# A change to a kernel

A Trainium2 kernel in Tile. Each change is traced through the code before it is run; then its result is given, and at the end why.

## The inputs

From the reference program:

~~~python
kernel_name = 'mk_perceiver_d4_seqx_r4_ac1f24'
~~~

The reference program's inputs, by name, type and shape:

~~~text
x: float32 [16, 64, 256]
ctx_768: float32 [16, 1024, 192]
mask_BxS2_bk0: bool [16, 1024]
L0_xattn_Wq: float32 [256, 256]
L0_xattn_Wk: float32 [256, 192]
L0_xattn_Wv: float32 [256, 192]
L0_xattn_Wo: float32 [256, 256]
L0_attn_ln_w: float32 [256]
L0_attn_ln_b: float32 [256]
L0_attn_in_proj_w: float32 [1288, 256]
L0_attn_conv_w: float32 [768, 4]
L0_attn_conv_b: float32 [768]
L0_attn_dt_bias: float32 [8]
L0_attn_A_log: float32 [8]
L0_attn_D: float32 [8]
L0_attn_norm_w: float32 [512]
L0_attn_out_proj_w: float32 [256, 512]
L0_ffn_gate_w: float32 [8, 256]
L0_ffn_up_w: float32 [8, 256, 256]
L0_ffn_up_b: float32 [8, 256]
L0_ffn_down_w: float32 [8, 256, 256]
L0_ffn_down_b: float32 [8, 256]
L0_ffn_sh_up_w: float32 [256, 256]
L0_ffn_sh_up_b: float32 [256]
L0_ffn_sh_down_w: float32 [256, 256]
L0_ffn_sh_down_b: float32 [256]
L1_xattn_Wq: float32 [256, 512]
L1_xattn_Wk: float32 [192, 512]
L1_xattn_Wv: float32 [192, 512]
L1_xattn_Wo: float32 [512, 256]
L1_xattn_bo: float32 [256]
L1_attn_norm_w: float32 [256]
L1_attn_in_proj_w: float32 [1024, 256]
L1_attn_in_proj_b: float32 [1024]
L1_attn_conv_w: float32 [512, 512, 4]
L1_attn_conv_b: float32 [512]
L1_attn_out_proj_w: float32 [256, 512]
L1_attn_out_proj_b: float32 [256]
L1_attn_A_log: float32 [512, 16]
L1_attn_D_param: float32 [512]
L1_attn_dt: float32 [512]
L1_attn_B_param: float32 [512, 16]
L1_attn_C_param: float32 [512, 16]
L1_ffn_gate_w: float32 [8, 256]
L1_ffn_w1: float32 [8, 256, 1024]
L1_ffn_b1: float32 [8, 1024]
L1_ffn_w2: float32 [8, 1024, 256]
L1_ffn_b2: float32 [8, 256]
L2_xattn_Wq: float32 [256, 512]
L2_xattn_Wk: float32 [192, 512]
L2_xattn_Wv: float32 [192, 512]
L2_xattn_Wo: float32 [512, 256]
L2_xattn_bo: float32 [256]
L2_attn_in_proj_w: float32 [1024, 256]
L2_attn_conv_w: float32 [512, 1, 4]
L2_attn_conv_b: float32 [512]
L2_attn_x_proj_w: float32 [48, 512]
L2_attn_dt_proj_w: float32 [512, 16]
L2_attn_dt_proj_b: float32 [512]
L2_attn_A_log: float32 [512, 16]
L2_attn_D: float32 [512]
L2_attn_norm_w: float32 [512]
L2_attn_out_proj_w: float32 [256, 512]
L2_ffn_gate_w: float32 [8, 256]
L2_ffn_correction_bias: float32 [8]
L2_ffn_Wg: float32 [8, 256, 128]
L2_ffn_Wu: float32 [8, 256, 128]
L2_ffn_Wd: float32 [8, 128, 256]
L2_ffn_Wg_s: float32 [256, 128]
L2_ffn_Wu_s: float32 [256, 128]
L2_ffn_Wd_s: float32 [128, 256]
L3_xattn_ln_x_g: float32 [192]
L3_xattn_ln_x_b: float32 [192]
L3_xattn_ln_l_g: float32 [256]
L3_xattn_ln_l_b: float32 [256]
L3_xattn_qn_g: float32 [64]
L3_xattn_kn_g: float32 [64]
L3_xattn_Wq: float32 [256, 256]
L3_xattn_Wkv: float32 [512, 192]
L3_xattn_Wlkv: float32 [512, 256]
L3_xattn_Wo: float32 [256, 256]
L3_xattn_bo: float32 [256]
L3_attn_Wq: float32 [256, 256]
L3_attn_Wk: float32 [256, 256]
L3_attn_Wv: float32 [256, 256]
L3_attn_Wo: float32 [256, 256]
L3_ffn_wg: float32 [256, 8]
L3_ffn_w1: float32 [8, 256, 1024]
L3_ffn_b1: float32 [8, 1024]
L3_ffn_w2: float32 [8, 1024, 256]
L3_ffn_b2: float32 [8, 256]
~~~

## The kernel

This version passes the check below. Parts that the changes do not touch are left out, as marked.

~~~python
from contextlib import ExitStack
import concourse.bass as bass
import concourse.tile as tile
from concourse import bass_utils, mybir
from concourse._compat import with_exitstack
from concourse.masks import make_identity
F32 = mybir.dt.float32
U8 = mybir.dt.uint8
AF = mybir.ActivationFunctionType
ALU = mybir.AluOpType
AX = mybir.AxisListType
PSUM = bass.MemoryType.PSUM
P = 128
B, TQ, D = 16, 64, 256
N = B * TQ
NT = N // P
S, C = 1024, 192
C1 = C - P
NKC = S // P
class Table:
    def __init__(self, *entries):
        self.at, self.n = {}, 0
        for name, width in entries:
            self.at[name] = (self.n, self.n + width)
            self.n += width
# ... lines 26 to 34 left out
    ("L3_xattn_ln_x_g", 2), ("L3_xattn_ln_x_b", 2), ("L3_xattn_ln_l_g", 2), ("L3_xattn_ln_l_b", 2),
    ("L3_xattn_qn_g", 1), ("L3_xattn_kn_g", 1),
    ("L3_ffn_b1", 64),
)
ROWS = Table(
    ("L0_ffn_sh_down_b", D), ("L1_xattn_bo", D), ("L1_attn_out_proj_b", D), ("L2_xattn_bo", D), ("L3_xattn_bo", D)
)
BCS = Table(("L0_attn_dt_bias", 8), ("L0_attn_A_log", 8), ("L0_attn_D", 8), ("L2_ffn_correction_bias", 8))
def bc(ap, axis, n):
    ap = ap.unsqueeze(axis)
# ... lines 45 to 50 stand in the diff
        self.set_order(False)
        nc = self.nc
        self.const = ctx.enter_context(tc.tile_pool(name="const", bufs=1))
        self.resid = ctx.enter_context(tc.tile_pool(name="resid", bufs=1))
        self.wpool = ctx.enter_context(tc.tile_pool(name="w", bufs=5))
        self.small = ctx.enter_context(tc.tile_pool(name="small", bufs=2))
        self.ident = self.const.tile([P, P], F32, name="ident")
        make_identity(nc, self.ident)
        self.ones = self.const.tile([P, P], F32, name="ones")
        nc.vector.memset(self.ones, 1.0)
        self.mhalf = self.const.tile([P, 64], F32, name="mhalf")
        nc.vector.memset(self.mhalf, -0.5)
        self.pcol = self.const.tile([P, COLS.n], F32, name="pcol")
        nc.scalar.dma_start(out=self.pcol, in_=a["pcol"])
        self.prow = self.const.tile([1, ROWS.n], F32, name="prow")
        nc.scalar.dma_start(out=self.prow, in_=a["prow"])
        self.pbc = self.const.tile([P, BCS.n], F32, name="pbc")
        nc.scalar.dma_start(out=self.pbc, in_=a["pbc"].to_broadcast([P, BCS.n]))
        self.downb = self.const.tile([8, 3, D], F32, name="downb")
        nc.scalar.dma_start(out=self.downb, in_=a["downb"])
        self.make_masks()
        self.X = self.resid.tile([P, NT, D], F32, name="X")
        self.xn = self.resid.tile([P, NT, D], F32, name="xn")
        self.xnT = self.resid.tile([P, 2, N], F32, name="xnT")
        self.rctx = self.resid.tile([P, B, NKC], F32, name="rctx")
# ... lines 76 to 98 left out
    def col(self, name, i=0, n=1, p=P):
        lo, hi = COLS.at[name]
        return self.pcol[:p, lo + i : lo + i + n]
    def cols(self, name):
        lo, hi = COLS.at[name]
        return self.pcol[:, lo:hi]
    def row(self, name):
        lo, hi = ROWS.at[name]
        return self.prow[:, lo:hi]
    def bcast(self, name):
        lo, hi = BCS.at[name]
        return self.pbc[:, lo:hi]
    def w(self, src, shape, name):
# ... lines 112 to 125 stand in the diff
        self.in_order(self.nc.tensor.transpose(out, in_, self.ident))
    def copy(self, i, out, in_):
        if i % 2 == 0:
            self.nc.vector.tensor_copy(out, in_)
        else:
            self.nc.scalar.copy(out, in_)
    def rsqrt(self, out, in_, scale, eps, n):
        nc = self.nc
        t = self.small.tile([P, 64], F32, tag="rs", name="rs")
# ... lines 135 to 141 stand in the diff
        rs = self.small.tile([P, NT], F32, tag="rstd", name="rstd")
# ... lines 143 to 149 stand in the diff
            )
    def to_T(self, dst, src, pool, tag, w=None, b=None):
        for g in range(2):
            for c in range(2):
                ps = pool.tile([P, 512], F32, tag=tag, name="psT")
                for k in range(4):
                    self.nc.tensor.transpose(
                        ps[:, k * P : (k + 1) * P], src[:, 4 * g + k, c * P : (c + 1) * P], self.ident
                    )
                out = dst[:, c, g * 512 : (g + 1) * 512]
                if w is None:
                    self.copy(c, out, ps)
                elif b is None:
                    self.nc.vector.tensor_scalar(out, ps, self.col(w, c), None, ALU.mult)
                else:
                    self.nc.vector.tensor_scalar(out, ps, self.col(w, c), self.col(b, c), ALU.mult, ALU.add)
    def xattn_pools(self, es, L):
        tc = self.tc
        return (
            es.enter_context(tc.tile_pool(name=f"{L}one", bufs=1)),
            es.enter_context(tc.tile_pool(name=f"{L}two", bufs=2)),
            es.enter_context(tc.tile_pool(name=f"{L}thr", bufs=3)),
            es.enter_context(tc.tile_pool(name=f"{L}ps_s", bufs=2, space=PSUM)),
            es.enter_context(tc.tile_pool(name=f"{L}ps_t", bufs=2, space=PSUM)),
            es.enter_context(tc.tile_pool(name=f"{L}ps_o", bufs=1, space=PSUM)),
        )
    def load_ctxT(self, pool, b):
        cT = pool.tile([P, S + 512], F32, tag="cT", name="cT")
        self.nc.sync.dma_start(out=cT, in_=self.a["ctxT"][b])
        return cT[:, :S], cT[:, S:]
    def ctx_sigma(self, b, cx):
        nc = self.nc
        st = self.small.tile([P, NKC, 6], F32, tag="st", name="st")
        mv = self.small.tile([P, NKC, 2], F32, tag="mv", name="mv")
        for j in range(NKC):
            nc.vector.bn_stats(st[:, j, :], cx[:, j, :])
            nc.vector.bn_aggr(mv[:, j, :], st[:, j, :])
        self.rsqrt(self.rctx[:, b, :], mv[:, :, 1], 1.0, 1e-5, NKC)
    def scores_exp(self, ps, pr, sm):
        nc = self.nc
        nm = self.small.tile([P, 1], F32, tag="nm", name="nm", bufs=4)
        nc.vector.tensor_reduce(nm, ps, AX.X, ALU.max, negate=True)
        nc.scalar.activation(pr, ps, AF.Exp, bias=nm, accum_out=sm)
    def transpose_keys(self, dst, pr, pool):
        for jh in range(2):
            pt = pool.tile([P, 512], F32, tag="t", name="pst")
            for j in range(4):
                jj = jh * 4 + j
                self.tr(pt[:, j * P : (j + 1) * P], pr[:, jj * P : (jj + 1) * P])
            self.copy(jh, dst[:, jh * 4 : jh * 4 + 4, :], pt.rearrange("p (j q) -> p j q", q=P))
    def xattn_direct(self, L):
        nc, tc, a = self.nc, self.tc, self.a
        H = 16
        wq = self.w(a[f"{L}_Wq"].rearrange("(k p) n -> p k n", p=P), [P, 2, D], "wq")
# ... lines 204 to 206 left out
        with ExitStack() as es:
            one = es.enter_context(tc.tile_pool(name=f"{L}one", bufs=1))
            two = es.enter_context(tc.tile_pool(name=f"{L}two", bufs=2))
            thr = es.enter_context(tc.tile_pool(name=f"{L}thr", bufs=3))
            ps_s = es.enter_context(tc.tile_pool(name=f"{L}ps_s", bufs=2, space=PSUM))
            ps_t = es.enter_context(tc.tile_pool(name=f"{L}ps_t", bufs=3, space=PSUM))
            ps_o = es.enter_context(tc.tile_pool(name=f"{L}ps_o", bufs=1, space=PSUM))
            own = one.tile([P, 2], F32, name="own")
            nc.vector.tensor_reduce(
                own, self.ident.rearrange("p (g h d) -> p h g d", h=2, d=16), AX.XY, ALU.add
# ... lines 217 to 219 left out
            nc.gpsimd.tensor_tensor(eye2, self.ident[:, :TQ], self.ident[:, TQ:], ALU.add)
            spread = one.tile([P, 2, P], F32, name="spread")
            nc.gpsimd.memset(spread, 0.0)
            for e in range(2):
                for h in range(2):
                    c0 = 32 * (2 * e + h)
                    nc.gpsimd.memset(spread[64 * h : 64 * h + 64, e, c0 : c0 + 32], 1.0)
            vs = []
            for i in range(2):
                v = one.tile([P, NKC, H, 32], F32, name=f"v{i}")
                nc.gpsimd.memset(v, 0.0)
                vs.append(v)
            self.layernorm(self.xn, self.X)
            self.to_T(self.xnT, self.xn, ps_t, "t")
            qb = one.tile([P, 2, B, 2, TQ], F32, name="qb")
            for g in range(2):
                for m in range(2):
                    ps = ps_t.tile([P, 512], F32, tag="t", name="psq")
                    for k in range(2):
                        self.mm(
                            ps, wq[:, k, m * P : (m + 1) * P], self.xnT[:, k, g * 512 : (g + 1) * 512], k == 0, k == 1
                        )
                    src = ps.rearrange("p (b q) -> p b q", q=TQ)
                    bs = slice(g * 8, g * 8 + 8)
                    nc.vector.tensor_scalar(qb[:, m, bs, 0, :], src, own[:, 0:1], None, ALU.mult)
                    nc.scalar.mul(qb[:, m, bs, 1, :], src, own[:, 1:2])
            ctxs, kTs, sums, os_ = {}, {}, {}, {}
            both = ps_o.tile([P, 2, 4, TQ], F32, name="o")
            def project(b, piece):
                if piece == 0:
                    ctxs[b] = self.load_ctxT(two, b)
                    kTs[b] = two.tile([P, 2, S], F32, tag="kT", name="kT")
                c0, c1 = ctxs[b]
                ps = [ps_t.tile([P, 512], F32, tag="t", name="psp") for _ in range(2)]
                if piece < 2:
                    ms = slice(piece * P, (piece + 1) * P)
                    for n in range(2):
                        self.mm(ps[n], wk[:, 0, ms], c0[:, n * 512 : (n + 1) * 512], True, False)
                    for n in range(2):
                        rows = slice(n * 64, (n + 1) * 64)
                        self.mm(ps[n], wk[rows, 1, ms], c1[rows, :], False, True)
                    for n in range(2):
                        nc.scalar.copy(kTs[b][:, piece, n * 512 : (n + 1) * 512], ps[n])
                else:
                    jh = piece - 2
                    v = vs[b % 2]
                    for n in range(2):
                        for i in range(2):
                            j = 4 * n + 2 * jh + i
                            self.mm(ps[n][:, i * D : (i + 1) * D], c0[:, j * P : (j + 1) * P], wv[:, 0, :], i == 0, False)
                    for i in range(2):
                        for n in range(2):
                            rows, jj = slice(n * 64, (n + 1) * 64), 2 * jh + i
                            self.mm(
                                ps[n][:, i * D : (i + 1) * D],
                                c1[rows, jj * P : (jj + 1) * P],
                                wv[rows, 1, :],
                                False,
                                i == 1,
                            )
                    for n in range(2):
                        j = 4 * n + 2 * jh
                        nc.vector.tensor_copy(
                            v[:, j : j + 2, :, :16], ps[n].rearrange("p (i h d) -> p i h d", i=2, d=16)
                        )
# ... lines 285 to 294 left out
            def exps(b, c, e, ps):
                if b not in sums:
                    sums[b] = two.tile([P, 2, 4], F32, tag="sums", name="sums")
                pr = thr.tile([P, S], F32, tag="pr", name="pr", bufs=4)
# ... lines 299 to 311 left out
            def divide(b):
                ri = two.tile([P, 2, 4], F32, tag="ri", name="ri")
                nc.vector.reciprocal(ri, sums[b])
                rd = two.tile([P, 2, 4, TQ], F32, tag="rd", name="rd")
                nc.gpsimd.tensor_tensor(
                    rd.rearrange("p e c q -> p (e c) q"),
                    bc(eye2, 1, 8),
                    bc(ri.rearrange("p e c -> p (e c)"), 2, TQ),
                    ALU.mult,
                )
                pb = ps_t.tile([P, 512], F32, tag="t", name="pb")
                for e in range(2):
                    self.mm(pb[:, : 4 * TQ], spread[:, e, :], rd[:, e], e == 0, e == 1)
                rb = two.tile([P, 4, TQ], F32, tag="rb", name="rb")
                nc.scalar.copy(rb, pb[:, : 4 * TQ].rearrange("p (c q) -> p c q", q=TQ))
                if b % 2 == 0:
                    os_[b // 2] = two.tile([P, 4, 2, TQ], F32, tag="oT", name="oT")
                nc.vector.tensor_tensor(os_[b // 2][:, :, b % 2, :], both[:, b % 2], rb, ALU.mult)
# ... lines 330 to 340 left out
            last = None
            for i, (b, c) in enumerate(steps):
# ... lines 343 to 346 left out
                pT = thr.tile([P, NKC, 2, P], F32, tag="pT", name="pT")
# ... lines 348 to 360 left out
                prs, last = nxt, (b, c, pT)
# ... lines 362 to 365 left out
    def xattn_folded(self, L):
        nc, tc, a = self.nc, self.tc, self.a
        H, DK = 8, 64
        wq = self.w(a[f"{L}_Wq"].rearrange("(k p) n -> p k n", p=P), [P, 2, 512], "wq")
# ... lines 370 to 374 left out
        with ExitStack() as es:
            one = es.enter_context(tc.tile_pool(name=f"{L}one", bufs=1))
            two = es.enter_context(tc.tile_pool(name=f"{L}two", bufs=2))
            thr = es.enter_context(tc.tile_pool(name=f"{L}thr", bufs=3))
            ps_s = es.enter_context(tc.tile_pool(name=f"{L}ps_s", bufs=2, space=PSUM))
            ps_t = es.enter_context(tc.tile_pool(name=f"{L}ps_t", bufs=2, space=PSUM))
# ... lines 381 to 384 left out
            qws, ctxs, cxs, sums, pTs, outs, ocs = {}, {}, {}, {}, {}, {}, {}
            def queries(g, m):
                if m == 0:
                    qws[g] = two.tile([P, 2, G, H, TQ], F32, tag="qw", name="qw", bufs=1)
                tok = slice(g * T, (g + 1) * T)
# ... lines 390 to 406 left out
            def load(b):
# ... lines 408 to 412 left out
                pTs[b] = two.tile([P, NKC, 512], F32, tag="pT", name="pT")
                sums[b] = two.tile([P, 4], F32, tag="sums", name="sums")
            def scores(b, r):
# ... lines 416 to 427 left out
                pr = thr.tile([P, S], F32, tag="pr", name="pr")
# ... lines 429 to 439 left out
            def diag(b):
                ri = two.tile([P, 4], F32, tag="ri", name="ri")
                nc.vector.reciprocal(ri, sums[b])
                rd = one.tile([P, 4, P], F32, tag="rd", name="rd")
                nc.gpsimd.tensor_tensor(rd, bc(self.ident, 1, 4), bc(ri, 2, P), ALU.mult)
                return rd
            def divide(b, rd):
                pb = ps_t.tile([P, 512], F32, tag="t", name="pb")
                self.mm(pb, self.ones, rd)
                rb = one.tile([P, 512], F32, tag="rb", name="rb")
                nc.scalar.copy(rb, pb)
                if b % G2 == 0:
                    ocs[b // G2] = one.tile([P, 2, H, T2], F32, tag="oc", name="oc")
                ts = slice(b % G2 * TQ, (b % G2 + 1) * TQ)
                for i, o in enumerate(outs[b]):
                    nc.vector.tensor_tensor(
                        ocs[b // G2][:, i, :, ts],
                        o.rearrange("p (h q) -> p h q", q=TQ),
                        rb.rearrange("p (h q) -> p h q", q=TQ),
                        ALU.mult,
                    )
            def output(g2):
                oc = ocs[g2]
                oT = one.tile([P, 4, T2], F32, tag="oT", name="oT")
# ... lines 464 to 487 left out
            pr = scores(0, 0)
# ... lines 489 to 512 left out
        nm = self.small.tile([P, 1], F32, tag="nm", name="nm", bufs=4)
        sm = self.small.tile([P, 1], F32, tag="sm", name="sm", bufs=4)
        ri = self.small.tile([P, 1], F32, tag="ri", name="ri", bufs=4)
        nc.vector.tensor_reduce(nm, ps, AX.X, ALU.max, negate=True)
        nc.scalar.activation(out, ps, AF.Exp, bias=nm, accum_out=sm)
        nc.vector.reciprocal(ri, sm)
        nc.vector.tensor_scalar(out, out, ri, None, ALU.mult)
    def mamba2(self):
        nc, tc, a = self.nc, self.tc, self.a
        L = "L0_attn"
        HD, NH = 64, 8
        w_in = a[f"{L}_in_proj_wT"].rearrange("(k p) n -> p k n", p=P)
        wx = self.w(w_in[:, :, 512:1280], [P, 2, 768], "wx")
# ... lines 526 to 528 left out
        with ExitStack() as es:
# ... lines 530 to 575 left out
            for t in range(NT):
# ... lines 577 to 591 left out
                m = two.tile([P, NH, P], F32, tag="mm", name="m")
# ... lines 593 to 608 left out
                sq = self.small.tile([P, 1], F32, tag="sq", name="sq")
                nc.scalar.activation(z, y, AF.Square, accum_out=sq)
                rs = self.small.tile([P, 1], F32, tag="rsy", name="rsy")
                self.rsqrt(rs, sq, 1.0 / 512, 1e-5, 1)
                pt = mid.tile([P, 512], F32, tag="m", name="pt")
# ... lines 614 to 619 left out
                po = mid.tile([P, 512], F32, tag="m", name="po")
# ... lines 621 to 633 left out
        nc.scalar.activation(l, l, AF.Exp, scale=-1.0)
# ... lines 635 to 647 left out
    def mamba_conv(self):
        nc, tc, a = self.nc, self.tc, self.a
        L = "L1_attn"
# ... lines 651 to 653 left out
        with ExitStack() as es:
# ... lines 655 to 690 left out
            sq = one.tile([P, NT], F32, name="sq")
            rs = one.tile([P, NT], F32, name="rs1")
# ... lines 693 to 744 left out
    def out_proj(self, oT, wo, pool, bias=None, rs=None):
# ... lines 746 to 758 left out
    def mamba1(self):
        nc, tc, a = self.nc, self.tc, self.a
        L = "L2_attn"
        NS, Q, TK, G = 16, 4, 256, 4
        w_in = self.w(a[f"{L}_in_proj_wT"].rearrange("(k p) n -> p k n", p=P), [P, 2, 1024], "w_in")
        wx = self.w(a[f"{L}_x_proj_wT"].rearrange("(k p) n -> p k n", p=P), [P, 4, 48], "wx")
        wdt = self.w(a[f"{L}_dt_proj_wT"], [NS, 512], "wdt")
        wo = self.w(a[f"{L}_out_proj_wT"].rearrange("(k p) n -> p k n", p=P), [P, 4, D], "wo")
        with ExitStack() as es:
# ... lines 768 to 835 left out
            for c in range(4):
# ... lines 837 to 848 left out
                for hf in range(2):
                    pt = mid.tile([P, 512], F32, tag="m", name="ptd")
# ... lines 851 to 859 left out
            ps_b = es.enter_context(tc.tile_pool(name=f"{L}ps_b", bufs=3, space=PSUM))
            ps_f = es.enter_context(tc.tile_pool(name=f"{L}ps_f", bufs=1, space=PSUM))
            sone = es.enter_context(tc.tile_pool(name=f"{L}sone", bufs=1))
# ... lines 863 to 865 left out
            for i in range(2):
                dA = sone.tile([P, 2, 2, G, P], F32, name=f"dA{i}")
                nc.gpsimd.memset(dA, 0.0)
                dAs.append(dA)
            unit = 0
            for q in range(Q):
                tq = slice(q * TK, (q + 1) * TK)
                py = ps_y.tile([P, 2, 2, TK], F32, tag="y", name="py")
                for g in range(NS // G):
                    pc = ps_c.tile([P, 2, G, P], F32, tag="c", name="pc")
                    dBT = []
                    for t in range(2):
                        tt = 2 * q + t
                        d = sthr.tile([P, G, 512], F32, tag="dBT", name="dBT")
                        for n in range(G):
                            nn = g * G + n
                            self.mm(pc[:, t, n, :], sel[:, nn, :], Cr[:, tt * P : (tt + 1) * P])
                            nc.gpsimd.tensor_scalar(d[:, n, :], duT[:, tt, :], Bt[:, tt, nn : nn + 1], None, ALU.mult)
                        dBT.append(d)
                    for cp in range(2):
# ... lines 886 to 888 left out
                        for ci in range(2):
                            c = 2 * cp + ci
                            src = dls[c][:, tq].rearrange("p (t b s) -> p t b s", t=2, b=2)[:, :, :, 1:]
                            for n in range(G):
                                nn = g * G + n
                                nc.scalar.activation(
                                    dA[:, ci, :, n, :].rearrange("p t (b s) -> p t b s", b=2)[:, :, :, 1:],
                                    src,
                                    AF.Exp,
                                    scale=wA[:, c, nn : nn + 1],
                                )
                            for t in range(2):
                                pb = ps_b.tile([P, G * P], F32, tag="b", name="pb")
                                for n in range(G):
                                    nc.tensor.transpose(
                                        pb[:, n * P : (n + 1) * P], dBT[t][:, n, c * P : (c + 1) * P], self.ident
                                    )
                                nc.vector.tensor_tensor_scan(
                                    h[:, ci, t].rearrange("p n s -> p (n s)"),
                                    dA[:, ci, t].rearrange("p n s -> p (n s)"),
                                    pb,
# ... lines 910 to 915 left out
                        for n in range(G):
                            self.mm(py[:, cp], self.ident, h[:, :, :, n, :], g == 0 and n == 0, False)
                yg = sone.tile([P, 4, TK], F32, tag="yg", name="yg")
                sq = sone.tile([P, 4, TK], F32, tag="sq", name="sqy")
# ... lines 920 to 922 left out
                nc.scalar.activation(sq, yg, AF.Square)
                pf = ps_f.tile([P, 512], F32, tag="f", name="pf")
                for t in range(2):
                    for c in range(4):
                        self.mm(pf[:, t : t + 1], sq[:, c, t * P : (t + 1) * P], self.ones[:, 0:1], c == 0, c == 3)
                rs = self.small.tile([P, 2], F32, tag="rs2", name="rs2")
                nc.vector.tensor_copy(rs, pf[:, 0:2])
                self.rsqrt(rs, rs, 1.0 / 512, 1e-8, 2)
                for t in range(2):
                    tt = 2 * q + t
                    po = ps_f.tile([P, 512], F32, tag="f", name="po")
                    for c in range(4):
                        self.mm(po[:, :D], yg[:, c, t * P : (t + 1) * P], wo[:, c, :], c == 0, c == 3)
                    nc.vector.scalar_tensor_tensor(
                        self.X[:, tt, :], po[:, :D], rs[:, t : t + 1], self.X[:, tt, :], ALU.mult, ALU.add
                    )
    def rms(self, x, pool, heads, bufs=1):
        nc = self.nc
        sq = pool.tile([P, heads, 64], F32, tag="sq", name="sq", bufs=bufs)
        rn = self.small.tile([P, heads], F32, tag="rn", name="rn")
        p, j, h, _ = x.shape
        nc.gpsimd.tensor_tensor(sq.rearrange("p (j h) d -> p j h d", j=j), x, x, ALU.mult)
        nc.vector.tensor_reduce(rn, sq, AX.X, ALU.add)
        nc.gpsimd.tensor_scalar(rn, rn, 1.0 / 64, 1e-16, ALU.mult, ALU.max)
        nc.gpsimd.tensor_tensor(rn, rn, self.mhalf[:, :heads], ALU.pow)
# ... lines 948 to 959 stand in the diff
            two = es.enter_context(tc.tile_pool(name=f"{L}two", bufs=2))
            dram = es.enter_context(tc.tile_pool(name=f"{L}dram", bufs=1, space=bass.MemoryType.DRAM))
            mid = es.enter_context(tc.tile_pool(name=f"{L}mid", bufs=5, space=PSUM))
            ps_s = es.enter_context(tc.tile_pool(name=f"{L}ps_s", bufs=1, space=PSUM))
            d_off = dram.tile([B, KEYS], F32, name="d_off")
            mask8 = two.tile([B, S], U8, tag="pr", name="mask8")
            nc.scalar.dma_start(out=mask8, in_=a["mask"])
            off = two.tile([B, S], F32, tag="pr", name="off")
            nc.vector.tensor_copy(off, mask8)
            nc.vector.tensor_scalar(off, off, 1.0, -1e30, ALU.subtract, ALU.mult)
            nc.sync.dma_start(out=d_off[:, :S], in_=off)
# ... lines 971 to 974 left out
            for i in range(2):
                for hh in range(2):
                    nc.sync.dma_start(out=halves[i, :, S + hh * 64 : S + hh * 64 + 64], in_=pad[:, (i + hh) % 2, :])
# ... lines 978 to 980 left out
            pb = mid.tile([P, 512], F32, tag="m", name="pbx")
            for k, n in enumerate((P, C1)):
                bk = one.tile([P, P], F32, name=f"bk{k}")
                nc.vector.tensor_scalar(bk, self.ones, self.col(f"{L}_ln_x_b", k), None, ALU.mult)
                self.mm(pb, bk[:n], wx[:n, k, :], k == 0, k == 1)
            nc.scalar.copy(bx, pb)
            for k in range(2):
                nc.vector.tensor_scalar(wx[:, k, :], wx[:, k, :], self.col(f"{L}_ln_x_g", k), None, ALU.mult)
            pm = mid.tile([P, 512], F32, tag="m", name="pmx")
            for k, n in enumerate((P, C1)):
# ... lines 991 to 1028 stand in the diff
            nc.gpsimd.memset(same, 0.0)
            for h in range(2):
                r = slice(h * 64, (h + 1) * 64)
                nc.gpsimd.memset(same[r, r], 1.0)
            oT = self.xn.rearrange("p t d -> p (t d)").rearrange("p (c n) -> p c n", c=2)
            kks, vvs = [], []
            for i in range(2):
                for lst, nm in ((kks, "kk"), (vvs, "vv")):
# ... lines 1037 to 1052 stand in the diff
                nc.sync.dma_start(out=offs[b], in_=d_off[b : b + 1, :].to_broadcast([P, KEYS]))
            def latents(b):
                own = slice(b % 2 * 64, b % 2 * 64 + 64)
                if b % 2 == 0:
                    pl = mid.tile([P, 512], F32, tag="m", name="pkl")
# ... lines 1058 to 1069 stand in the diff
                pp = [mid.tile([P, 512], F32, tag="m", name="pkv") for _ in range(2)]
                for n in range(2):
                    jj = 4 * n + j
                    self.mm(pp[n], c0[:, jj * P : (jj + 1) * P], wx[:, 0, :], True, False)
                for n in range(2):
                    r = slice(n * 64, (n + 1) * 64)
                    self.mm(pp[n], c1[r, j * P : (j + 1) * P], wx[r, 1, :], False, True)
# ... lines 1077 to 1083 stand in the diff
                            bx[:, i * D : (i + 1) * D],
# ... lines 1085 to 1104 stand in the diff
                ps = ps_s.tile([P, 3 * 512], F32, tag="s", name="pss")
                ql = qb[:, c, b].rearrange("p h q -> p (h q)")
                for n0 in range(0, KEYS, 512):
                    cols = slice(n0, min(n0 + 512, KEYS))
# ... lines 1109 to 1116 stand in the diff
                for j0 in range(0, KT, 4):
                    pt = mid.tile([P, 512], F32, tag="m", name="ptp")
# ... lines 1119 to 1125 stand in the diff
                    st["po"] = mid.tile([P, 512], F32, tag="m", name="po")
                for j in range(KT):
                    for h in range(2):
                        self.mm(
                            st["po"][h * 64 : (h + 1) * 64, c * TQ : (c + 1) * TQ],
                            vvs[b % 2][:, j, 2 * c + h, :],
                            pT[:, j, h * TQ : (h + 1) * TQ],
# ... lines 1133 to 1158 stand in the diff
                    load(b + 1)
# ... lines 1160 to 1179 stand in the diff
        nc, tc, a = self.nc, self.tc, self.a
        L = "L3_attn"
        H, HD = 16, 16
        wqk = self.wpool.tile([P, 2, 2, D], F32, tag="w", name="wqk")
        for i, n in enumerate(("Wq", "Wk")):
            nc.gpsimd.dma_start(out=wqk[:, :, i, :], in_=a[f"{L}_{n}"].rearrange("(k p) n -> p k n", p=P))
        wv = self.w(a[f"{L}_Wv"].rearrange("(k p) n -> p k n", p=P), [P, 2, D], "wv")
        wo = self.w(a[f"{L}_Wo"].rearrange("(k p) n -> p k n", p=P), [P, 4, D], "wo")
        with ExitStack() as es:
            one = es.enter_context(tc.tile_pool(name=f"{L}one", bufs=1))
# ... lines 1190 to 1198 left out
            for i in range(2):
                aug = one.tile([P, 2 * H, 32], F32, name=f"aug{i}")
                nc.gpsimd.memset(aug, 0.0)
                augs.append(aug)
                v = one.tile([P, H, 32], F32, name=f"v{i}")
                nc.gpsimd.memset(v, 0.0)
                vs.append(v)
            self.layernorm(self.xn, self.X)
            self.to_T(self.xnT, self.xn, mid, "m")
            for t in range(NT):
                tok = slice(t * P, (t + 1) * P)
                aug = augs[t % 2]
                ps = mid.tile([P, 512], F32, tag="m", name="pqk")
                for k in range(2):
                    self.mm(ps, self.xnT[:, k, tok], wqk[:, k], k == 0, k == 1)
                ps3 = ps.rearrange("p (h d) -> p h d", d=HD)
                m = two.tile([P, 2 * H], F32, tag="mean", name="m")
                nc.vector.tensor_reduce(m, ps3, AX.X, ALU.add)
                nc.vector.tensor_scalar(m, m, 1.0 / HD, None, ALU.mult)
                nc.vector.tensor_tensor(aug[:, :, :HD], ps3, bc(m, 2, HD), ALU.subtract)
                sq = two.tile([P, 2 * H, HD], F32, tag="sq", name="sq")
                nc.gpsimd.tensor_tensor(sq, aug[:, :, :HD], aug[:, :, :HD], ALU.mult)
                nc.vector.tensor_reduce(m, sq, AX.X, ALU.add)
                nc.vector.tensor_scalar(aug[:, :, HD], m, 1.0 / (HD - 1), None, ALU.mult)
                qb = two.tile([P, 4, 2, 4, TQ], F32, tag="qb", name="qb")
                ka = two.tile([P, 4, P], F32, tag="ka", name="ka")
                for i in range(2):
                    pt = mid.tile([P, 4, P], F32, tag="m", name="pt")
                    for c in range(4):
                        h = i * H + 4 * c
                        nc.tensor.transpose(pt[:, c, :], aug[:, h : h + 4, :].rearrange("p h d -> p (h d)"), self.ident)
                    if i == 1:
                        nc.scalar.copy(ka, pt)
                        continue
                    for c in range(4):
                        one_head = bc(bc(own, 2, TQ), 1, 2)
                        all_heads = bc(pt[:, c, :].rearrange("p (b q) -> p b q", q=TQ), 2, 4)
                        nc.vector.tensor_tensor(qb[:, c], all_heads, one_head, ALU.mult)
                v = vs[t % 2]
                pv = mid.tile([P, 512], F32, tag="m", name="pv")
                for k in range(2):
                    self.mm(pv[:, :D], self.xnT[:, k, tok], wv[:, k, :], k == 0, k == 1)
                nc.scalar.copy(v[:, :, :HD], pv[:, :D].rearrange("p (h d) -> p h d", d=HD))
                ps = ps_s.tile([P, 8, 2, TQ], F32, tag="s", name="pss")
                for g in range(8):
                    c, h = divmod(2 * g, 4)
                    for b in range(2):
                        ql = qb[:, c, b, h : h + 2, :].rearrange("p h q -> p (h q)")
                        self.mm(ps[:, g, b, :], ql, ka[:, c, b * TQ : (b + 1) * TQ])
                pr = two.tile([P, 8, 2, TQ], F32, tag="pr", name="pr")
                mx = two.tile([P, 8, 2], F32, tag="mx", name="mx")
                nc.vector.tensor_reduce(mx, ps, AX.X, ALU.max)
                nc.vector.tensor_tensor(pr, ps, bc(mx, 3, TQ), ALU.subtract)
                nc.scalar.activation(pr, pr, AF.Exp)
                nc.vector.tensor_reduce(mx, pr, AX.X, ALU.add)
                nc.vector.reciprocal(mx, mx)
                nc.gpsimd.tensor_tensor(pr, pr, bc(mx, 3, TQ), ALU.mult)
                pT = two.tile([P, 8, 2, TQ], F32, tag="pT", name="pT")
                for i in range(2):
                    pt = mid.tile([P, 4, 2, TQ], F32, tag="m", name="ptp")
                    for g in range(4):
                        nc.tensor.transpose(
                            pt[:, g].rearrange("p h q -> p (h q)"),
                            pr[:, 4 * i + g].rearrange("p b k -> p (b k)"),
                            self.ident,
                        )
                    self.copy(i, pT[:, 4 * i : 4 * i + 4], pt)
                oT = two.tile([P, 4, P], F32, tag="oT", name="oT")
                for b in range(2):
                    o = ps_o.tile([P, 4, TQ], F32, tag=f"o{b}", name=f"o{b}")
                    r = slice(b * 64, (b + 1) * 64)
# ... lines 1270 to 1278 left out
        ps = pool.tile([P, 512], F32, tag=tag, name="pgate")
# ... lines 1280 to 1308 left out
    def add_down_bias(self, comb, i, big, mid, pool, more=None):
# ... lines 1310 to 1313 left out
        cT = pool.tile([8, N], F32, name="combT")
        nc.vector.tensor_copy(cT, pc[:8, :])
        for t in range(NT):
            tok = slice(t * P, (t + 1) * P)
# ... lines 1318 to 1347 left out
    def moe_pools(self, es, L):
        tc = self.tc
        return (
            es.enter_context(tc.tile_pool(name=f"{L}one", bufs=1)),
            es.enter_context(tc.tile_pool(name=f"{L}two", bufs=2)),
            es.enter_context(tc.tile_pool(name=f"{L}big", bufs=2, space=PSUM)),
            es.enter_context(tc.tile_pool(name=f"{L}mid", bufs=4, space=PSUM)),
# ... lines 1355 to 1357 left out
        L = "L0_ffn"
# ... lines 1359 to 1403 left out
        L = "L1_ffn"
# ... lines 1405 to 1418 left out
    def ffn2(self):
        nc, a = self.nc, self.a
        L = "L2_ffn"
        NG, I = 4, P
        wg = self.w(a[f"{L}_gate_wT"].rearrange("(k p) n -> p k n", p=P), [P, 2, 8], "wg")
        with ExitStack() as es:
# ... lines 1425 to 1444 left out
            for e in range(-1, 8):
                src = [a[f"{L}_{k}_s"] if e < 0 else a[f"{L}_{k}"][e] for k in ("Wg", "Wu", "Wd")]
# ... lines 1447 to 1469 left out
        L = "L3_ffn"
# ... lines 1471 to 1482 left out
            before = one.tile([P, 2 * NT, 8], F32, name="before")
# ... lines 1484 to 1526 left out
    L = "L0_xattn"
# ... lines 1528 to 1531 left out
    for L in ("L1_xattn", "L2_xattn"):
# ... lines 1533 to 1536 left out
    L = "L0_attn"
    d[f"{L}_in_proj_wT"] = i[f"{L}_in_proj_w"].T
    d[f"{L}_out_proj_wT"] = i[f"{L}_out_proj_w"].T
    L = "L1_attn"
# ... lines 1541 to 1543 left out
    L = "L2_attn"
# ... lines 1545 to 1620 left out
~~~

## The check

Each version is built for the chip and then run in the instruction-level simulator with its race detector on. The run must end, and the outputs must be finite and agree with the reference within bounds. A version can fail by a data race, a semaphore race, a deadlock, NaN or inf, wrong values, a read of memory that it has not written, or a refusal by the build. The simulator fills memory that was never written with NaN and refuses most reads of bytes that still belong to an earlier tile. Tile gives a tile its slot at its first write; tiles of one tag take their slots in the order in which the code first writes them, while other ready work may be reordered; a deadlock over slots is found when the kernel is built. The race detector takes semaphore waits and drains, with what follows from them, as order. Queue order serves between TensorE's matmuls and transposes, except in the row-tile case below; on another engine it does not order a compute instruction's write after an earlier compute instruction's read, whatever the distance. It also counts as data races, when nothing orders them, two engines on one PSUM bank and 32-partition quadrant, reads included; two matmuls from different row tiles of one tiling mode into one bank and quadrant; and two Pool instructions in which different Q7 cores both read or both write the same 16 partitions, the cores being counted from each operand's start partition. A wait on an engine's compute instruction covers its earlier compute instructions. Most reads of SBUF or PSUM bytes last written under another tensor's name are refused, padding included.

## Change 1, to the kernel above

~~~diff
--- before.py
+++ after.py
@@ -45,6 +45,15 @@
     shape = list(ap.shape)
     shape[axis] = n
     return ap.to_broadcast(shape)
+class Queue:
+    def __init__(self, then, engine):
+        self.then, self.engine = then, engine
+    def __getattr__(self, op):
+        def call(*args, **kwargs):
+            ins = getattr(self.engine, op)(*args, **kwargs)
+            self.then(ins)
+            return ins
+        return call
 class Net:
     def __init__(self, ctx, tc, a):
         self.ctx, self.tc, self.nc, self.a = ctx, tc, tc.nc, a
@@ -112,14 +121,16 @@
         t = self.wpool.tile(shape, F32, tag="w", name=name)
         self.nc.gpsimd.dma_start(out=t, in_=src)
         return t
-    def in_order(self, ins):
+    def in_order(self, ins, engine="pe"):
         if self.ordered:
-            if self.last_pe is not None:
+            if engine in self.queued:
                 order = mybir.DependencyInfo(mybir.DependencyClass.NoSync, mybir.DependencyReason.DATA)
-                self.tc.add_manual_dep(ins.ins, self.last_pe, order, reason="in_order")
-            self.last_pe = ins.ins.name
+                self.tc.add_manual_dep(ins.ins, self.queued[engine], order, reason="in_order")
+            self.queued[engine] = ins.ins.name
     def set_order(self, on):
-        self.ordered, self.last_pe = on, None
+        self.ordered, self.queued = on, {}
+    def queue(self, name, engine):
+        return Queue(lambda ins: self.in_order(ins, name), engine)
     def mm(self, out, lhsT, rhs, start=True, stop=True):
         self.in_order(self.nc.tensor.matmul(out, lhsT=lhsT, rhs=rhs, start=start, stop=stop))
     def tr(self, out, in_):
@@ -135,7 +146,7 @@
         p = out.shape[0]
         nc.gpsimd.tensor_scalar(t[:p, :n], in_, scale, eps, ALU.mult, ALU.add)
         nc.gpsimd.tensor_tensor(out, t[:p, :n], self.mhalf[:p, :n], ALU.pow)
-    def layernorm(self, dst, src, eps=1e-5):
+    def layernorm(self, dst, src, eps=1e-5, twice=False):
         nc = self.nc
         st = self.small.tile([P, NT, 6], F32, tag="st", name="st")
         mv = self.small.tile([P, NT, 2], F32, tag="mv", name="mv")
@@ -143,7 +154,10 @@
         for t in range(NT):
             nc.vector.bn_stats(st[:, t, :], src[:, t, :])
             nc.vector.bn_aggr(mv[:, t, :], st[:, t, :])
-        self.rsqrt(rs, mv[:, :, 1], 1.0, eps, NT)
+        if twice:
+            self.rsqrt(rs, mv[:, :, 1], 1.0 + eps, eps * eps, NT)
+        else:
+            self.rsqrt(rs, mv[:, :, 1], 1.0, eps, NT)
         for t in range(NT):
             nc.vector.tensor_scalar(
                 dst[:, t, :], src[:, t, :], mv[:, t, 0:1], rs[:, t : t + 1], ALU.subtract, ALU.mult
@@ -948,12 +962,13 @@
         nc.vector.tensor_tensor(x, x, bc(rn.rearrange("p (j h) -> p j h", j=j), 3, 64), ALU.mult)
     def xattn3(self):
         nc, tc, a = self.nc, self.tc, self.a
+        dve, act = self.queue("dve", nc.vector), self.queue("act", nc.scalar)
         L = "L3_xattn"
         H, KT = 4, NKC + 1
         KEYS = KT * P
+        wx = self.w(a[f"{L}_WkvT"].rearrange("(k p) n -> p k n", p=P), [P, 2, 512], "wx")
         wq = self.w(a[f"{L}_WqT"].rearrange("(k p) n -> p k n", p=P), [P, 2, D], "wq")
         wl = self.w(a[f"{L}_WlkvT"].rearrange("(k p) n -> p k n", p=P), [P, 2, 512], "wl")
-        wx = self.w(a[f"{L}_WkvT"].rearrange("(k p) n -> p k n", p=P), [P, 2, 512], "wx")
         wo = self.w(a[f"{L}_WoT"].rearrange("(k p) n -> p k n", p=P), [P, 2, D], "wo")
         with ExitStack() as es:
             one = es.enter_context(tc.tile_pool(name=f"{L}one", bufs=1))
@@ -991,38 +1006,12 @@
                 self.mm(pm, mean[:n], wx[:n, k, :], k == 0, k == 1)
             for k in range(2):
                 nc.vector.tensor_tensor(wx[:, k, :], wx[:, k, :], pm, ALU.subtract)
-            self.layernorm(self.xn, self.X)
-            self.layernorm(self.xn, self.xn)
-            self.to_T(self.xnT, self.xn, mid, "m", f"{L}_ln_l_g", f"{L}_ln_l_b")
             gain = one.tile([P, 1], F32, name="gain")
             nc.vector.tensor_scalar(
                 gain, self.col(f"{L}_qn_g"), self.col(f"{L}_kn_g"), -(64**-0.5), ALU.mult, ALU.mult
             )
             qb = one.tile([P, 2, B, 2, TQ], F32, name="qb")
             nc.gpsimd.memset(qb, 0.0)
-            for t in range(NT):
-                ps = mid.tile([P, 512], F32, tag="m", name="psq")
-                for k in range(2):
-                    self.mm(ps[:, :D], self.xnT[:, k, t * P : (t + 1) * P], wq[:, k, :], k == 0, k == 1)
-                q = two.tile([P, 1, H, 64], F32, tag="q", name="q")
-                nc.scalar.copy(q, ps[:, :D].rearrange("p (j h d) -> p j h d", j=1, h=H))
-                self.rms(q, one, H)
-                pt = mid.tile([P, 512], F32, tag="m", name="ptq")
-                for c in range(2):
-                    nc.tensor.transpose(
-                        pt[:, c * P : (c + 1) * P],
-                        q[:, 0, 2 * c : 2 * c + 2, :].rearrange("p h d -> p (h d)"),
-                        self.ident,
-                    )
-                for h in range(2):
-                    r = slice(h * 64, (h + 1) * 64)
-                    nc.vector.tensor_scalar(
-                        qb[r, :, 2 * t : 2 * t + 2, h, :],
-                        pt[r, : 2 * P].rearrange("p (c b q) -> p c b q", c=2, b=2),
-                        gain[r],
-                        None,
-                        ALU.mult,
-                    )
             eye2 = one.tile([P, TQ], F32, name="eye2")
             nc.gpsimd.tensor_tensor(eye2, self.ident[:, :TQ], self.ident[:, TQ:], ALU.add)
             same = one.tile([P, P], F32, name="same")
@@ -1037,16 +1026,21 @@
                     x = one.tile([P, KT, H, 64], F32, name=f"{nm}{i}")
                     nc.gpsimd.memset(x[64 - 64 * i : 128 - 64 * i, NKC], 0.0)
                     lst.append(x)
-            ctxs, offs, kvl, st = {}, {}, {}, {}
-            def norm(x, n):
+            ctxs, offs, kvl, st, late = {}, {}, {}, {}, []
+            def square(x, n):
                 sq = two.tile([P, 2 * H, 64], F32, tag="sq", name="sq")
-                rn = self.small.tile([P, 2 * H], F32, tag="rnk", name="rnk", bufs=4)
+                act.activation(sq[:, : n * H].rearrange("p (j h) d -> p j h d", j=n), x, AF.Square)
+                return x, n, sq
+            def roots(x, n, sq):
+                rn = self.small.tile([P, 2 * H], F32, tag="rnk", name="rnk", bufs=6)
                 r = rn[:, : n * H]
-                nc.scalar.activation(sq[:, : n * H].rearrange("p (j h) d -> p j h d", j=n), x, AF.Square)
-                nc.vector.tensor_reduce(r, sq[:, : n * H], AX.X, ALU.add)
+                dve.tensor_reduce(r, sq[:, : n * H], AX.X, ALU.add)
                 nc.gpsimd.tensor_scalar(r, r, 1.0 / 64, 1e-16, ALU.mult, ALU.max)
                 nc.gpsimd.tensor_tensor(r, r, self.mhalf[:, : n * H], ALU.pow)
-                nc.vector.tensor_tensor(x, x, bc(r.rearrange("p (j h) -> p j h", j=n), 3, 64), ALU.mult)
+                late.append((x, r.rearrange("p (j h) -> p j h", j=n)))
+            def scale():
+                x, r = late.pop(0)
+                dve.tensor_tensor(x, x, bc(r, 3, 64), ALU.mult)
             def load(b):
                 ctxs[b] = self.load_ctxT(two, b)
                 offs[b] = two.tile([P, KEYS], F32, tag="offb", name="offb")
@@ -1058,12 +1052,12 @@
                     for k in range(2):
                         self.mm(pl, self.xnT[:, k, b * TQ : b * TQ + P], wl[:, k, :], k == 0, k == 1)
                     kvl[0] = two.tile([P, 512], F32, tag="kvl", name="kvl")
-                    nc.scalar.copy(kvl[0], pl)
+                    act.copy(kvl[0], pl)
                 for i, dst in enumerate((kks[b % 2], vvs[b % 2])):
                     nc.gpsimd.tensor_copy(
                         dst[own, NKC].rearrange("p h d -> p (h d)"), kvl[0][own, i * D : (i + 1) * D]
                     )
-                norm(kks[b % 2][:, NKC : NKC + 1], 1)
+                return kks[b % 2][:, NKC : NKC + 1]
             def project(b, j):
                 c0, c1 = ctxs[b]
                 kk, vv = kks[b % 2], vvs[b % 2]
@@ -1077,7 +1071,7 @@
                 for i, dst in enumerate((kk, vv)):
                     for n in range(2):
                         jj = 4 * n + j
-                        nc.vector.scalar_tensor_tensor(
+                        dve.scalar_tensor_tensor(
                             dst[:, jj].rearrange("p h d -> p (h d)"),
                             pp[n][:, i * D : (i + 1) * D],
                             self.rctx[:, b, jj : jj + 1],
@@ -1085,20 +1079,30 @@
                             ALU.mult,
                             ALU.add,
                         )
-                norm(kk[:, j : j + 5 : 4], 2)
+                    if i == 0:
+                        s = square(kk[:, j : j + 5 : 4], 2)
+                return s
             def keys_T(b):
                 kk = kks[b % 2]
                 st["kT"] = kT = one.tile([P, 2, KEYS], F32, tag="kT", name="kT")
+                pts = [[mid.tile([P, 512], F32, tag="m", name="ptk") for _ in range(2)] for _ in range(2)]
+                last = mid.tile([P, 512], F32, tag="m", name="ptl")
+                def move(c, j):
+                    pt, at = (last, c) if j == NKC else (pts[c][j // 4], j % 4)
+                    self.tr(
+                        pt[:, at * P : (at + 1) * P], kk[:, j, 2 * c : 2 * c + 2, :].rearrange("p h d -> p (h d)")
+                    )
                 for c in range(2):
-                    for j0 in range(0, KT, 4):
-                        pt = mid.tile([P, 512], F32, tag="m", name="ptk")
-                        m = min(4, KT - j0)
-                        for j in range(m):
-                            self.tr(
-                                pt[:, j * P : (j + 1) * P],
-                                kk[:, j0 + j, 2 * c : 2 * c + 2, :].rearrange("p h d -> p (h d)"),
-                            )
-                        nc.scalar.copy(kT[:, c, j0 * P : (j0 + m) * P], pt[:, : m * P])
+                    for j in (0, 1, 2, 4, 5, 6):
+                        move(c, j)
+                for c in range(2):
+                    move(c, NKC)
+                act.copy(kT[:, :, S:], last[:, : 2 * P].rearrange("p (c k) -> p c k", c=2))
+                for c in range(2):
+                    for j in (3, 7):
+                        move(c, j)
+                        j0 = j // 4 * 4
+                        act.copy(kT[:, c, j0 * P : (j0 + 4) * P], pts[c][j // 4])
             def scores(b, c):
                 if c == 0:
                     st["sums"] = self.small.tile([P, 2], F32, tag="sums", name="sums")
@@ -1109,8 +1113,8 @@
                     self.mm(ps[:, cols], ql, st["kT"][:, c, cols])
                 pr = two.tile([P, KEYS], F32, tag="pr", name="pr")
                 nm = self.small.tile([P, 1], F32, tag="nm", name="nm", bufs=4)
-                nc.vector.tensor_tensor_reduce(pr, ps[:, :KEYS], offs[b], 1.0, 3e38, ALU.add, ALU.min, nm)
-                nc.scalar.activation(pr, pr, AF.Exp, bias=nm, scale=-1.0, accum_out=st["sums"][:, c : c + 1])
+                dve.tensor_tensor_reduce(pr, ps[:, :KEYS], offs[b], 1.0, 3e38, ALU.add, ALU.min, nm)
+                act.activation(pr, pr, AF.Exp, bias=nm, scale=-1.0, accum_out=st["sums"][:, c : c + 1])
                 return pr
             def probs_T(c, pr):
                 pT = two.tile([P, KT, P], F32, tag="pT", name="pT")
@@ -1119,7 +1123,11 @@
                     m = min(4, KT - j0)
                     for j in range(m):
                         self.tr(pt[:, j * P : (j + 1) * P], pr[:, (j0 + j) * P : (j0 + j + 1) * P])
-                    self.copy(1 - c * (j0 == 4), pT[:, j0 : j0 + m], pt[:, : m * P].rearrange("p (j q) -> p j q", q=P))
+                    src = pt[:, : m * P].rearrange("p (j q) -> p j q", q=P)
+                    if c == 1 and j0 == 4:
+                        dve.tensor_copy(pT[:, j0 : j0 + m], src)
+                    else:
+                        act.copy(pT[:, j0 : j0 + m], src)
                 return pT
             def values(b, c, pT):
                 if c == 0:
@@ -1133,26 +1141,55 @@
                             j == 0,
                             j == KT - 1,
                         )
-            def diag(b):
+            def diag():
                 ri = self.small.tile([P, 2], F32, tag="ri2", name="ri2")
-                nc.vector.reciprocal(ri, st["sums"])
+                dve.reciprocal(ri, st["sums"])
                 rd = two.tile([P, 2, TQ], F32, tag="rd", name="rd")
                 nc.gpsimd.tensor_tensor(rd, bc(eye2, 1, 2), bc(ri, 2, TQ), ALU.mult)
                 return rd
-            def divide(b, rd):
-                tok = slice(b * TQ, (b + 1) * TQ)
+            def spread(rd):
                 pb = mid.tile([P, 512], F32, tag="m", name="pb")
                 self.mm(pb[:, :P], same, rd)
                 rb = two.tile([P, 2, TQ], F32, tag="rb", name="rb")
-                nc.scalar.copy(rb, pb[:, :P].rearrange("p (c q) -> p c q", c=2))
-                nc.vector.tensor_tensor(
-                    oT[:, :, tok], st["po"][:, :P].rearrange("p (c q) -> p c q", c=2), rb, ALU.mult
-                )
+                act.copy(rb, pb[:, :P].rearrange("p (c q) -> p c q", c=2))
+                return rb
             self.set_order(True)
             load(0)
-            latents(0)
             for j in range(4):
-                project(0, j)
+                s = project(0, j)
+                if late:
+                    scale()
+                roots(*s)
+            scale()
+            self.layernorm(self.xn, self.X, twice=True)
+            self.to_T(self.xnT, self.xn, mid, "m", f"{L}_ln_l_g", f"{L}_ln_l_b")
+            q = self.xn.rearrange("p t (h d) -> p t h d", h=H)
+            for i in range(4):
+                ps = mid.tile([P, 512], F32, tag="m", name="psq")
+                for t in range(2):
+                    tt = 2 * i + t
+                    for k in range(2):
+                        self.mm(
+                            ps[:, t * D : (t + 1) * D], self.xnT[:, k, tt * P : (tt + 1) * P], wq[:, k, :], k == 0, k == 1
+                        )
+                act.copy(q[:, 2 * i : 2 * i + 2], ps.rearrange("p (t h d) -> p t h d", t=2, h=H))
+                roots(*square(q[:, 2 * i : 2 * i + 2], 2))
+            lat = square(latents(0), 1)
+            roots(*lat)
+            for i in range(4):
+                scale()
+                pt = mid.tile([P, 512], F32, tag="m", name="ptq")
+                for c in range(2):
+                    for t in range(2):
+                        self.tr(
+                            pt[:, (2 * c + t) * P : (2 * c + t + 1) * P],
+                            q[:, 2 * i + t, 2 * c : 2 * c + 2, :].rearrange("p h d -> p (h d)"),
+                        )
+                src = pt.rearrange("p (c b q) -> p c b q", c=2, b=4)
+                bs = slice(4 * i, 4 * i + 4)
+                dve.tensor_scalar(qb[:64, :, bs, 0, :], src[:64], gain[:64], None, ALU.mult)
+                act.mul(qb[64:, :, bs, 1, :], src[64:], gain[64:])
+            scale()
             for b in range(B):
                 more = b + 1 < B
                 if more:
@@ -1160,20 +1197,37 @@
                 keys_T(b)
                 pr0 = scores(b, 0)
                 if more:
-                    latents(b + 1)
-                    project(b + 1, 0)
+                    lat = latents(b + 1)
+                    s = project(b + 1, 0)
+                    lat = square(lat, 1)
+                    roots(*s)
+                    roots(*lat)
                 pr1 = scores(b, 1)
                 if more:
-                    project(b + 1, 1)
-                    project(b + 1, 2)
-                rd = diag(b)
+                    s = project(b + 1, 1)
+                    scale()
+                    scale()
+                    roots(*s)
+                    s = project(b + 1, 2)
+                rd = diag()
+                if more:
+                    roots(*s)
+                    scale()
                 pT0 = probs_T(0, pr0)
                 if more:
-                    project(b + 1, 3)
+                    s = project(b + 1, 3)
+                rb = spread(rd)
                 values(b, 0, pT0)
+                if more:
+                    scale()
+                    roots(*s)
                 pT1 = probs_T(1, pr1)
                 values(b, 1, pT1)
-                divide(b, rd)
+                dve.tensor_tensor(
+                    oT[:, :, b * TQ : (b + 1) * TQ], st["po"][:, :P].rearrange("p (c q) -> p c q", c=2), rb, ALU.mult
+                )
+                if more:
+                    scale()
             self.set_order(False)
             self.out_proj(oT, wo, mid, self.row(f"{L}_bo"))
     def attn3(self):
~~~

### Trace

1. Hunks in order.
 - Adds `Queue`, a wrapper that passes each issued instruction to `in_order`.
 - `in_order` gains an engine key, `self.queued`, replacing `last_pe`.
 - `layernorm` gains `twice`.
 - `wx` is loaded first in tag `w`.
 - The double layernorm and the query loop move out of the setup; tile `q` and the `rms` call go.
 - `norm` is split into `square`, `roots`, `scale` with a list `late`; `rnk` goes from 4 to 6 bufs.
 - `latents` returns a view; `project` returns the pending square.
 - `keys_T` opens five `mid` tiles at once.
 - `scores`, `probs_T`, `diag` use the wrappers; `divide` becomes `spread` plus an inline product.
 - The prologue and loop are rewritten; queries live in `self.xn`.

2. `Queue`. `__getattr__` runs only for missing names, so `then` and `engine` resolve normally. `set_order(False)` in `__init__` creates `queued` before use. Keys "pe", "dve", "act" each chain only within one engine, so the NoSync edge matches one queue. The wrapper needs `ins.ins` from vector and scalar ops, as matmul already supplies; nothing printed contradicts it.

3. `twice`. With variance v, the first pass gives (x-m)/sqrt(v+e), whose variance is v/(v+e). The second multiplies by 1/sqrt(v/(v+e)+e). The product is 1/sqrt(v+e(v+e)) = 1/sqrt(v(1+e)+e²). The call passes scale `1.0 + eps` and addend `eps * eps`. Values are equal.

4. `wx` first in `w`: four weights in five slots, loads still in code order. Closed by `bufs=5`.

5. `late` as a FIFO.
 - Prologue: j=0 appends p0; j=1 pops p0, appends p1; after j=3 one `scale()` pops p3, leaving it empty.
 - Queries append q0..q3, then the latent: five entries. The loop pops q0..q3; the following `scale()` pops the latent.
 - Loop: [p0, lat]; after project 1 both are popped and p1 appended; p2 appended, p1 popped; after project 3 p2 is popped, p3 appended; the end pops p3.
 - At b=15 `more` is false, so nothing is left or popped.
 Five live `rnk` tiles fit six slots.

6. Tag `sq`, two slots. p0's square and the latent's square are live together, then both reduces follow before project 1's square writes. Every later square has its reduce before a second further square. The ACT wait for a slot always points to an earlier DVE reduce.

7. Does `keys_T` exhaust PSUM? `mid` has 5 banks and `ps_s` 3, eight in all. First writes run pts[0][0] (j=0), pts[0][1] (j=4), pts[1][0], pts[1][1], `last`, the tile() order too. In program order every earlier `mid` tile is finished: `st["po"]` is read by the `oT` product, which precedes `keys_T`; pkv, pb, ptp and pl have their readers earlier. So five slots come free without needing anything later. `pts` frees at the copies after j=3 and j=7; the next `mid` tile is written only later.

8. Cross-queue cycle? PE: keys_T, scores 0, latents and project 0, scores 1, projects 1 and 2, probs 0, project 3, spread, values 0, probs 1, values 1. `ps_s` has one slot: scores 1 needs the reduce of scores 0, which is before project 0's writes on DVE. ACT: kT copies, exp 0, kvl, squares, exp 1, squares p1 and p2, pT copies, square p3, rb, pT copies. `reciprocal` needs exp 1, whose inputs are earlier on both queues. `po` plus the ptp tiles stay within five, as those are read promptly. Each wait points backwards in program order, so program order itself is a valid schedule; no cycle exists.

9. `keys_T` indices. Chunks 0,1,2,4,5,6 come from projects 0..2; 3 and 7 from project 3, scaled at the end of the previous trip. `at` for the latent is c, so `last[:, :256]` viewed (c k) fits `kT[:, :, 1024:1152]`. The four other copies fill 0..511 and 512..1023 for each c. All of kT is written under its name before scores read it.

10. Query layout. `psq` for t=0 fills columns 0..255, t=1 256..511. t=1's start clears the written-bits of the bank, but t=0's group is complete; the Trainium skill's PSUM page says only bits are cleared, not data. In `ptq`, column (2c+t)*128 + bb*64 + q equals c*256 + (2t+bb)*64 + q, and token tile 2i+t holds batches 4i+2t+bb: matches `bs`. For i=3, bs = 12..15. Rows 0..63 go to h=0, rows 64..127 to h=1; the untouched halves of `qb` keep the Pool memset.

11. Is the `ptq` read a bank collision, DVE on rows 0..63 and ACT on 64..127? Quadrants 0-1 and 2-3 differ, and the PSUM page allows different quadrants of a bank at once. `act.mul` with `gain[64:]` is a per-partition scale, legal on ACT.

12. `self.xn` reuse. Layernorm writes xn, `to_T` reads it, `act.copy` overwrites it as q, scale updates in place, transposes read, then `oT` (the same tile) is written. q is viewed from that very tile, so these are write-after-read and read-after-write pairs on one tracked name. The first `oT` write is after all sixteen q transposes.

13. NoSync beside a real dependence. On ACT, `act.copy(q[...])` is directly followed by the Square that reads it, and `in_order` adds a NoSync edge between exactly that pair. Could it replace the data wait? The edge is recorded in addition to the access-history dependence; no printed line removes one. It is the only adjacent ACT pair with a direct RAW; on DVE, reduce and scale are separated by Pool ops. It stays a small doubt about the builder.

14. Latents. For b=0 `pl` reads xnT after `to_T`; other batches read `kvl[0]`, refreshed on even b. Each half of chunk NKC is written, either by memset or by copy, before Square covers 128 partitions. Zero rows give (1e-16)^-0.5 = 1e8 times 0, finite.

15. Values elsewhere. `diag` reads `st["sums"]` after both exps and before b+1 replaces it; `rb` holds the spread reciprocals until the inline product, which has the old form. SBUF shrinks: `q` and the `one` pool's `sq` go, two small `rnk` tiles come.

16. No certain fault was found. The riskiest new access is the five-bank `keys_T`, closed by the `oT` product that frees `po` before it; the next is the ACT copy-to-Square pair, covered by tracked access history. The forecast is a pass.

Verdict before the run: it passes the check (chance of passing: 77 in 100).

### Result

The version passed the check. It also gave the right result on a Trainium2 chip.

## Why change 1 passed

A near version deadlocked:

~~~text
DeadlockException: Deadlock detected!
Tile offb_16767 (needed by I-16768, InstDMACopy from kernel.py::1047) is waiting for a slot of tag 'offb' (without tag= or offset=, a tile's tag is its name) of pool 'L3_xattntwo' (bufs=2); all of that tag's slots are held by offb_16342, offb_16562.
Tile cT_16975 (needed by I-16976, InstDMACopy from kernel.py::192) is waiting for a slot of tag 'cT' (without tag= or offset=, a tile's tag is its name) of pool 'L3_xattntwo' (bufs=2); all of that tag's slots are held by cT_16560, cT_16765.
[cut]
~~~

From that version to this one:

~~~diff
--- before.py
+++ after.py
@@ -1033,5 +1033,5 @@
                 return x, n, sq
             def roots(x, n, sq):
-                rn = self.small.tile([P, 2 * H], F32, tag="rnk", name="rnk", bufs=4)
+                rn = self.small.tile([P, 2 * H], F32, tag="rnk", name="rnk", bufs=6)
                 r = rn[:, : n * H]
                 dve.tensor_reduce(r, sq[:, : n * H], AX.X, ALU.add)
~~~

A place that one number breaks is the slot count of tag `rnk`. `roots` writes a new `rn` with `dve.tensor_reduce`, and that slot stays held until the matching `scale()` reads it.

In the prologue four query `roots(*square(...))` calls and then `roots(*lat)` run before the first `scale()` of `for i in range(4):`. Five `rn` tiles are therefore live at once, and `bufs=6` holds them.

The near version differs only by `bufs=4`. There the latent's reduce needs the slot of the first query's `rn`, which only that query's `scale()` frees. Both run on `dve`, and `in_order` chains that `scale()` behind the reduce, so neither can go.

The printed message names `offb` and `cT` of pool `L3_xattntwo`, both with `bufs=2` and both full. These are likely later context loads stuck behind the same stop; the `rnk` line itself is not in the printed part. As that one number is all that differs, it is the cause.

The rule comes from the code and the message: a tile whose slot is freed only by an instruction that an ordered queue chains behind the first write of a new tile of its tag must, in that order, have a slot of its own beside the new tile's. In the kernel before the change, `norm` reduced and scaled in one call, so four slots sufficed.

The trace in hindsight. Step 5 decided it: it ran `late` as a FIFO, counted q0 to q3 plus the latent as five entries, and set them against six slots. The recount gives the same five, and at most two in the main loop. Step 16 ranks the five-bank `keys_T` as riskiest; the near run shows that `rnk` is another tight place, though step 5 had already closed it. Step 13's doubt about a NoSync edge beside a real dependence is settled for the simulator by the pass, and the chip gave the right result too. Steps 2 and 13 leaned on the builder's unseen treatment of wrapped instructions and edges.

To carry over. When a reduce-and-scale helper is split so that the scales are deferred on an explicitly ordered queue, count the most results pending at once, prologue included, and compare it with the tag's `bufs`.
